# A change to a kernel

A Trainium2 kernel in raw Bass for eight cores. Each change is traced through the code before it is run; then its result is given, and at the end why.

## The inputs

From the reference program:

~~~python
kernel_name = 'mk_seq_postln_d1_jaxref_2048_d365c6'
~~~

The reference program's inputs, by name, type and shape, before any split over the cores:

~~~text
L0_attn_u: float32 [4, 4096, 2048]
L0_attn_A_factors: float32 [8, 2, 2]
L0_attn_W_b_rank: float32 [2048, 64]
L0_attn_W_b_state: float32 [64, 256]
L0_attn_W_c_rank: float32 [256, 64]
L0_attn_W_c_model: float32 [64, 2048]
L0_attn_D_vec: float32 [2048]
L0_ffn_gate_w: float32 [8192, 2048]
L0_ffn_gate_b: float32 [8192]
L0_ffn_val_w: float32 [8192, 2048]
L0_ffn_val_b: float32 [8192]
L0_ffn_out_w: float32 [2048, 8192]
L0_ffn_out_b: float32 [2048]
~~~

## The kernel

This version passes the check below. Parts that the changes do not touch are left out, as marked.

~~~python
import contextlib
import numpy as np
import ml_dtypes
import concourse.bass as bass
import concourse.mybir as mybir
from concourse.bass_utils import run_bass_kernel_spmd
F32 = mybir.dt.float32
BF16 = mybir.dt.bfloat16
FP8 = mybir.dt.float8e4
BF = ml_dtypes.bfloat16
AF = mybir.ActivationFunctionType
ALU = mybir.AluOpType
AX = mybir.AxisListType
NCORE = 8
TOK = 2048
DM = 2048
HID = 8192
NT = 16
NK = 16
NH = 64
NJ = 2 * NH
NA = 28
NVA = 25
NG = 4
NP = 4
INV_D = 1.0 / DM
INV_W = 1.0 / (DM * HID)
EPS = 1e-5
MAGIC = 12582912.0
NWS = 4
NWQ = 4
NOW = 4
NHS = 3
NHQ = 20
NZ = 6
(C_EPS, C_TG, C_TGN, C_TV, C_TVN, C_TO, C_TON, C_ISV, C_TOTG, C_TOTV,
 C_TOTO, C_ISO) = range(12)
G_, V_ = 0, 1
JOBS = [(G_, i) for i in range(NA)]
# ... lines 40 to 43 left out
VORDER = [i for m, i in JOBS if m == V_]
VAL_AT = [[] for _ in range(NJ)]
for _q in range(NH):
    VAL_AT[_q * NVA // NH].append(_q)
OWS = NA
OWQ = OWS + 50
OW_AT = [[] for _ in range(NJ + 1)]
# ... lines 51 to 53 left out
C_GXI = 16
C_MH = 32
C_S2 = 48
C_SH = 64
C_T = 80
NCOL = 112
def build_program(debug=False):
    nc = bass.Bass("TRN2", target_bir_lowering=False,
                   dynamic_dma_scratch_size=4096)
    def dram_in(name, shape, dt=F32):
        return nc.dram_tensor(name, shape, dt, kind="ExternalInput").ap()
    u_h = dram_in("u", [TOK, DM])
    ut_h = dram_in("ut", [NG, NP, 128, 2048])
    gw_h = dram_in("gw", [NH, 128, DM])
    vw_h = dram_in("vw", [NH, 128, DM])
    ow_h = dram_in("ow", [NH, 128, DM])
    gb_h = dram_in("gb", [128, NH])
    vb_h = dram_in("vb", [128, NH])
    ob_h = dram_in("ob", [128, DM])
    dv_h = dram_in("dv", [128, DM])
    wbr_h = dram_in("wbr", [128, 1024])
    wbs_h = dram_in("wbs", [64, 256])
    wcr_h = dram_in("wcr", [128, 128])
    wcm_h = dram_in("wcm", [64, DM])
    a_h = dram_in("afac", [64, 32])
    idf_h = dram_in("idf", [128, 128])
    idb_h = dram_in("idb", [128, 128], BF16)
    out_h = nc.dram_tensor("out", [TOK, DM], F32, kind="ExternalOutput").ap()
    scr_kind = "ExternalOutput" if debug else "Internal"
    x1_scr = nc.dram_tensor("x1_scr", [NT, 128, DM], F32, kind=scr_kind).ap()
    sg_scr = nc.dram_tensor("sg_scr", [NA, 128, TOK], F32, kind=scr_kind).ap()
    h_scr = nc.dram_tensor("h_scr", [NH, 128, TOK], F32, kind=scr_kind).ap()
    oq_scr = nc.dram_tensor("oq_scr", [4, 4, 128, 16, 512], FP8,
                            kind=scr_kind).ap()
    ctx = contextlib.ExitStack()
    def keep(name, shape, dt=F32):
        return ctx.enter_context(nc.sbuf_tensor(name, shape, dt))
    cols = keep("cols", [128, NCOL])
    idf = keep("idf_s", [128, 128])
    idb = keep("idb_s", [128, 128], BF16)
    ones = keep("ones", [128, 128])
    acc_w = [keep("acc_g", [128, NH]), keep("acc_v", [128, NH])]
    acc_o = keep("acc_o", [128, NH])
    gbc = keep("gbc", [128, NH])
    vbc = keep("vbc", [128, NH])
    a_bc = keep("a_bc", [64, 32])
    rs = keep("rs", [128, 8])
    zs = keep("zs", [128, 16])
    junk = [keep("junk%d" % i, [128, 2048], BF16) for i in range(2)]
    p12 = contextlib.ExitStack()
    def shared(name, shape, dt=F32):
        return p12.enter_context(nc.sbuf_tensor(name, shape, dt))
    X = shared("X", [128, NK, TOK], BF16)
    srow = shared("srow", [128, TOK])
    wst = [shared("wst%d" % i, [128, DM]) for i in range(NWS)]
    ph1 = contextlib.ExitStack()
    def first(name, shape, dt=F32):
        return ph1.enter_context(nc.sbuf_tensor(name, shape, dt))
    utb = [first("utb%d" % i, [128, 2048]) for i in range(NP)]
    ub = [first("ub%d" % i, [128, DM]) for i in range(3)]
    x1b = [first("x1b%d" % i, [128, DM]) for i in range(2)]
    xq = [first("xq%d" % i, [128, DM], BF16) for i in range(2)]
    dp1 = first("dp1", [128, DM])
    wcm = first("wcm_s", [64, DM])
    wbr = first("wbr_s", [128, 1024])
    gbx = [first("gbx%d" % i, [128, 128]) for i in range(2)]
    t1b = first("t1b", [64, 512])
    t2b = t1b
    gmat = first("gmat", [64, 64])
    ph1.close()
    ph2 = contextlib.ExitStack()
    def second(name, shape, dt=F32):
        return ph2.enter_context(nc.sbuf_tensor(name, shape, dt))
    wq = [second("wq%d" % i, [128, NK, 128], BF16) for i in range(NWQ)]
    sgnb = [second("sgnb%d" % i, [128, 2048], BF16) for i in range(2)]
    oqb = [second("oqb%d" % i, [128, 4, 2, 512], FP8) for i in range(2)]
    sg = [second("sg%d" % i, [128, TOK]) for i in range(2)]
    hb = [second("hb%d" % i, [128, TOK]) for i in range(2)]
    hmax = second("hmax", [128, TOK])
# ... lines 133 to 136 left out
    def third(name, shape, dt=F32):
        return ctx.enter_context(nc.sbuf_tensor(name, shape, dt))
# ... lines 139 to 149 left out
    btT = x1b[0][:, 1024:1152]
    wcr = x1b[0][:, 1152:1280]
    pA = ctx.enter_context(nc.psum_tensor("pA", [128, 2048], F32))
    pB = ctx.enter_context(nc.psum_tensor("pB", [128, 2048], F32))
    pset = [pA, pB]
    p_t1 = pB[:, 0:512]
    p_t2 = pB[:, 512:1024]
    p_y = pA
    p_tr = pB[:, 1024:2048].bitcast(BF16)
    def sem(name):
        return ctx.enter_context(nc.semaphore(name))
    def sems(name, n):
        return [sem("%s%d" % (name, i)) for i in range(n)]
    d_setup = sem("d_setup")
    d_ut = sems("d_ut", NP)
    d_u = sems("d_u", 3)
    d_w = sems("d_w", NWS)
    d_os = sems("d_os", 2)
    d_vs = sems("d_vs", 4)
    d_sg = sem("d_sg")
    st_sg = sems("st_sg", 2)
    d_ow = sems("d_ow", NOW)
    d_hs = sems("d_hs", NHS)
    d_x1 = sems("d_x1", NZ)
    d_ob = sem("d_ob")
    st_x1 = sems("st_x1", 2)
# ... lines 176 to 181 left out
    v_g = sem("v_g")
    v_t1 = sem("v_t1")
    v_t2 = sem("v_t2")
    v_sum = sem("v_sum")
    v_y = sem("v_y")
    v_x1 = sem("v_x1")
    v_xq = sem("v_xq")
    v_xt = sem("v_xt")
    v_srow = sem("v_srow")
    v_totg = sem("v_totg")
    v_thg = sem("v_thg")
# ... lines 193 to 206 left out
    v_z = sem("v_z")
    v_mean = sem("v_mean")
    v_out = sem("v_out")
    a_rs = sem("a_rs")
    a_abs = sem("a_abs")
    a_vabs = sem("a_vabs")
    a_wq = sem("a_wq")
    a_silu = sem("a_silu")
    a_oa = sem("a_oa")
    a_oq = sem("a_oq")
    a_zs = sem("a_zs")
    g_dp1 = sem("g_dp1")
    g_ud = sem("g_ud")
    g_x1 = sem("g_x1")
    p_btt = sem("p_btt")
    p_g = sem("p_g")
    p_t1s = sem("p_t1s")
    p_t2s = sem("p_t2s")
    p_ys = sem("p_ys")
    p_xt = sem("p_xt")
    p_totg = sem("p_totg")
    p_totv = sem("p_totv")
# ... lines 229 to 233 left out
    def col(i, n=1):
        return cols[:, i:i + n]
    def w_src(j):
        return (gw_h if JOBS[j][0] == G_ else vw_h)[JOBS[j][1], :, :]
    def slot_count(i, n):
        return 16 * (i // n + 1)
    NPA = NH
    def sp(e):
        e.dma_start(a_bc[:, :], a_h[:, :]).then_inc(d_setup, 16)
        e.dma_start(wbs, wbs_h[:, :]).then_inc(d_setup, 16)
        e.dma_start(wcr, wcr_h[:, :]).then_inc(d_setup, 16)
        e.dma_start(idf[:, :], idf_h[:, :]).then_inc(d_setup, 16)
        e.dma_start(wbr[:, :], wbr_h[:, :]).then_inc(d_setup, 16)
        e.dma_start(dp1[:, :], dv_h[:, :]).then_inc(d_setup, 16)
        e.dma_start(wcm[:, :], wcm_h[:, :]).then_inc(d_setup, 16)
        e.dma_start(idb[:, :], idb_h[:, :]).then_inc(d_setup, 16)
        e.dma_start(gbc[:, :], gb_h[:, :]).then_inc(d_setup, 16)
        e.dma_start(vbc[:, :], vb_h[:, :]).then_inc(d_setup, 16)
        def load_ut(b):
            for q in range(NP):
                if b >= 1:
                    e.wait_ge(p_t1s, b)
                e.dma_start(utb[q][:, :], ut_h[b, q, :, :]
                            ).then_inc(d_ut[q], 16)
        def load_u(s):
            if s >= 3:
                e.wait_ge(v_xq, s - 2)
            e.dma_start(ub[s % 3][:, :], u_h[s * 128:(s + 1) * 128, :]
                        ).then_inc(d_u[s % 3], 16)
        def store_x1(s):
            e.wait_ge(v_x1, s + 1)
            e.dma_start(x1_scr[s, :, :], x1b[s % 2][:, :]
                        ).then_inc(st_x1[s % 2], 16)
        def load_pa(j):
            if j >= NWS:
                e.wait_ge(a_abs, j - NWS + 1)
            e.dma_start(wst[j % NWS][:, :], gw_h[j, :, :]
                        ).then_inc(d_w[j % NWS], 16)
        load_ut(0)
        load_u(0)
        load_u(1)
        per = NPA // NT
        for s in range(NT):
            for j in range(s * per, (s + 1) * per):
                load_pa(j)
                if j % per == 3 and s + 2 < NT:
                    load_u(s + 2)
            if s % 4 == 1 and s // 4 + 1 < NG:
                load_ut(s // 4 + 1)
            if s >= 1:
                store_x1(s - 1)
        def load_w(j):
            if j < NWS:
                e.wait_ge(a_abs, NPA - NWS + j + 1)
            else:
                e.wait_ge(a_wq, j - NWS + 1)
            e.dma_start(wst[j % NWS][:, :], w_src(j)
                        ).then_inc(d_w[j % NWS], 16)
        def load_os(n):
            if n >= 2:
                if n - 2 < NH:
                    e.wait_ge(a_oa, n - 1)
                else:
                    e.wait_ge(a_oq, n - 2 - NH + 1)
            e.dma_start(os_[n % 2][:, :], ow_h[n % NH, :, :]
                        ).then_inc(d_os[n % 2], 16)
        def store_oq(b):
            e.wait_ge(v_oq, 2 * b + 2)
            r = (b % 8) * 2
            e.dma_start(
                oq_scr[:, b // 8, :, r:r + 2, :].rearrange("n p k d -> p n (k d)"),
                oqb[b % 2][:, :, :, :].rearrange("p n k d -> p n (k d)")
            ).then_inc(st_oq[b % 2], 16)
        def store_h(v):
            e.wait_ge(v_h, v + 1)
            e.dma_start(h_scr[VORDER[v], :, :], hb[v % 2][:, :]
                        ).then_inc(st_h[v % 2], 16)
        def load_vs(q):
            if q >= 4:
                e.wait_ge(a_vabs, q - 3)
            elif q == 3:
                e.wait_ge(st_x1[0], 16 * (NT // 2))
            e.dma_start(vst[q % 4][:, :], vw_h[q, :, :]
                        ).then_inc(d_vs[q % 4], 16)
        def store_sg(i):
            e.wait_ge(a_silu, i + 1)
            e.dma_start(sg_scr[i, :, :], sg[i % 2][:, :]
                        ).then_inc(st_sg[i % 2], 16)
        def load_sg(k):
            if k == 0:
                e.wait_ge(st_sg[0], 16 * (NA // 2))
                e.wait_ge(st_sg[1], 16 * (NA // 2))
            else:
                e.wait_ge(v_h, VORDER.index(k - 1) + 1)
            e.dma_start(sg[1][:, :], sg_scr[k, :, :]).then_inc(d_sg, 16)
        for j in range(NWS):
            load_w(j)
        e.wait_ge(g_ud, NT)
        e.wait_ge(v_y, NT)
        store_x1(NT - 1)
        e.wait_ge(v_xq, NT)
        for q in VAL_AT[0]:
            load_vs(q)
        for j in range(NWS, 7):
            load_w(j)
        oq_due, v_due = 0, 0
        for j in range(NJ):
# ... lines 341 to 363 left out
        def load_x1(g, t):
            n = 4 * g + t
            if n >= NZ:
                e.wait_ge(st_out[n % NZ], 16 * (n // NZ))
            e.dma_start(zb[n % NZ][:, :], x1_scr[n, :, :]
                        ).then_inc(d_x1[n % NZ], 16)
        def load_hs(q):
            if q >= NHS:
                e.wait_ge(v_hq, q - NHS + 1)
            g, c = q // 16, q % 16
            e.dma_start(hs[q % NHS][:, :, :],
                        h_scr[4 * c:4 * c + 4, :, g * 512:(g + 1) * 512]
                        .rearrange("k p t -> p k t")
                        ).then_inc(d_hs[q % NHS], 16)
        def load_ow(w):
            if w >= NOW:
                e.wait_ge(p_ch, 4 * (w - NOW) + 4)
            e.dma_start(owb[w % NOW][:, :, :], oq_scr[(w // 4) % 4, w % 4]
                        ).then_inc(d_ow[w % NOW], 16)
        def store_out(n):
            e.wait_ge(v_out, n + 1)
            e.dma_start(out_h[n * 128:(n + 1) * 128, :], zb[n % NZ][:, :]
                        ).then_inc(st_out[n % NZ], 16)
# ... lines 387 to 425 left out
    def pe(e):
        e.wait_ge(d_setup, 10 * 16)
        e.wait_ge(v_bfly, 1)
        e.transpose(p_t1[:, 0:64], bf0[:, 0:128], idf[0:64, 0:64])
# ... lines 430 to 434 left out
        e.matmul(p_t2[0:64, 0:64], btT[:, 64:128], wcr[:, 64:128],
                 start=False, stop=True).then_inc(p_g, 1)
        e.wait_ge(v_g, 1)
        def turn(s):
            e.wait_ge(v_xq, s + 1)
            if s >= 1:
                e.wait_ge(v_srow, s)
            for k in range(NK):
                e.transpose(p_tr[:, k * 128:(k + 1) * 128],
                                 xq[s % 2][:, k * 128:(k + 1) * 128],
                                 idb[:, :])
            e.transpose(p_t1[:, 0:128], gbx[s % 2][:, :], idf[:, :]
                        ).then_inc(p_xt, 1)
        for b in range(NG):
            if b >= 1:
                e.wait_ge(v_t1, b)
                e.wait_ge(v_srow, 4 * b - 2)
            for q in range(NP):
                e.wait_ge(d_ut[q], 16 * (b + 1))
                for k in range(4):
                    kt = q * 4 + k
                    mm = e.matmul(p_t1[0:64, :],
                                  wbr[:, kt * 64:(kt + 1) * 64],
                                  utb[q][:, k * 512:(k + 1) * 512],
                                  start=(kt == 0), stop=(kt == NK - 1))
            mm.then_inc(p_t1s, 1)
            e.wait_ge(v_t1, b + 1)
            e.matmul(p_t2[0:64, :], gmat[:, :], t1b[:, :], start=True,
                     stop=True).then_inc(p_t2s, 1)
            e.wait_ge(v_t2, b + 1)
            for t in range(4):
                s = 4 * b + t
                if s >= 1:
                    e.wait_ge(v_y, s)
                for c in range(4):
                    e.matmul(p_y[:, c * 512:(c + 1) * 512],
                             t2b[:, t * 128:(t + 1) * 128],
                             wcm[:, c * 512:(c + 1) * 512], start=True,
                             stop=True).then_inc(p_ys, 1)
                if s >= 2:
                    turn(s - 2)
        turn(NT - 2)
        turn(NT - 1)
        e.wait_ge(v_totg, 1)
        e.matmul(p_t2[:, 0:1], ones[:, :], col(C_TOTG), start=True,
                 stop=True).then_inc(p_totg, 1)
        for j in range(NJ):
            ps = pset[j % 2]
            e.wait_ge(v_wq, j + 1)
            if j == NVA:
                e.wait_ge(v_totv, 1)
                e.wait_ge(v_ev, j - 1)
                e.matmul(ps[:, 0:1], ones[:, :], col(C_TOTV), start=True,
                         stop=True).then_inc(p_totv, 1)
                e.wait_ge(v_thv, 1)
            elif j == OWQ:
                e.wait_ge(v_toto, 1)
                e.wait_ge(v_ev, j - 1)
                e.matmul(ps[:, 0:1], ones[:, :], col(C_TOTO), start=True,
                         stop=True).then_inc(p_toto, 1)
                e.wait_ge(v_tho, 1)
            elif j >= 2:
                e.wait_ge(v_ev, j - 1)
            elif j == 0:
                e.wait_ge(v_y, NT)
            else:
                e.wait_ge(v_srow, NT)
            for n in range(4):
                if j == 0:
                    e.wait_ge(v_xt, 4 * n + 4)
                for k in range(NK):
                    mm = e.matmul(ps[:, n * 512:(n + 1) * 512],
                                  wq[j % NWQ][:, k, :],
                                  X[:, k, n * 512:(n + 1) * 512],
                                  start=(k == 0), stop=(k == NK - 1))
            mm.then_inc(p_job, 1)
        e.wait_ge(v_habs, 1)
        for s in range(NT):
            mm = e.transpose(pA[:, s * 128:(s + 1) * 128],
                             hmax[:, s * 128:(s + 1) * 128], idf[:, :])
        mm.then_inc(p_mt, 1)
        e.wait_ge(v_bch, 1)
        for s in range(NT):
            mm = e.transpose(pB[:, s * 128:(s + 1) * 128],
                             sg[0][:, s * 128:(s + 1) * 128], idf[:, :])
        mm.then_inc(p_shrow, 1)
        e.wait_ge(v_shrow, 1)
        for g in range(NG):
            for n in range(4):
# ... lines 524 to 527 left out
                for c in range(16):
                    q = g * 16 + c
                    w = d * 4 + c // 4
                    if c % 4 == 0:
                        e.wait_ge(d_ow[w % NOW], slot_count(w, NOW))
                    if n == 0:
                        e.wait_ge(v_hq, q + 1)
                    for k in range(4):
                        kt = c * 4 + k
                        for t in range(4):
                            mm = e.matmul(
# ... lines 539 to 541 left out
                                start=(kt == 0), stop=(kt == NH - 1))
                    mm.then_inc(p_ch, 1)
    def dve(e):
        e.memset(col(C_EPS), float(EPS))
        e.memset(ones[:, :], 1.0)
        e.drain()
        e.engine_nop().then_inc(v_const, 1)
        e.wait_ge(d_setup, 10 * 16)
        e.tensor_copy(bf0, wbs)
        cur, nxt = bf0, bf1
        for lvl in range(8):
# ... lines 553 to 566 left out
            cur, nxt = nxt, cur
        e.drain()
        e.engine_nop().then_inc(v_bfly, 1)
        e.wait_ge(p_btt, 1)
        e.tensor_copy(btT, p_t1[:, 0:128]).then_inc(v_btt, 1)
        e.wait_ge(p_g, 1)
        e.tensor_copy(gmat[:, :], p_t2[0:64, 0:64]).then_inc(v_g, 1)
        def take_y(s):
            b, t = s // 4, s % 4
            if t == 0:
                e.wait_ge(p_t1s, b + 1)
                e.tensor_copy(t1b[:, :], p_t1[0:64, :]).then_inc(v_t1, 1)
                e.wait_ge(p_t2s, b + 1)
                e.tensor_copy(t2b[:, :], p_t2[0:64, :]).then_inc(v_t2, 1)
            e.wait_ge(g_ud, s + 1)
            for c in range(4):
                e.wait_ge(p_ys, 4 * s + c + 1)
                op = e.scalar_tensor_tensor(
                    ub[s % 3][:, c * 512:(c + 1) * 512],
                    p_y[:, c * 512:(c + 1) * 512], 1.0,
                    ub[s % 3][:, c * 512:(c + 1) * 512], ALU.mult, ALU.add,
                    accum_out=rs[:, 4 * (s % 2) + c:4 * (s % 2) + c + 1])
            op.then_inc(v_y, 1)
            e.drain()
            nm = col(C_T + s % 2)
            e.tensor_reduce(nm, rs[:, 4 * (s % 2):4 * (s % 2) + 4], AX.X,
                            ALU.add)
            e.drain()
            e.tensor_single_scalar(nm, nm, -INV_D, ALU.mult
                                   ).then_inc(v_sum, 1)
        def finish_x(s):
            nm, rc = col(C_T + s % 2), col(C_T + 6 + s % 2)
            mx, sc = col(C_T + 8), col(C_T + 9)
            xb, zt = x1b[s % 2], ub[s % 3]
            e.wait_ge(a_rs, s + 1)
            if s >= 2:
                e.wait_ge(st_x1[s % 2], 16 * (s // 2))
            e.tensor_scalar(xb[:, :], zt[:, :], nm, rc, ALU.add, ALU.mult
                            ).then_inc(v_x1, 1)
            e.drain()
            e.tensor_reduce(mx, xb[:, :], AX.X, ALU.max,
                            apply_absolute_value=True)
            e.drain()
            e.tensor_scalar(col(C_GXI + s), mx, 1e-5, 1.0 / 127.0, ALU.max,
                            ALU.mult)
            e.drain()
            e.reciprocal(sc, col(C_GXI + s))
            e.drain()
            e.tensor_scalar(zt[:, :], xb[:, :], sc, MAGIC, ALU.mult, ALU.add)
            e.drain()
            if s >= 2:
                e.wait_ge(p_xt, s - 1)
            e.tensor_single_scalar(xq[s % 2][:, :], zt[:, :], MAGIC,
                                   ALU.subtract)
            e.tensor_copy(gbx[s % 2][:, :], col(C_GXI + s)
                          .to_broadcast([128, 128])).then_inc(v_xq, 1)
        def put_xt(s):
            e.wait_ge(p_xt, s + 1)
            e.tensor_copy(X[:, :, s * 128:(s + 1) * 128],
                          p_tr.rearrange("p (k t) -> p k t", t=128)
                          ).then_inc(v_xt, 1)
            e.tensor_copy(srow[:, s * 128:(s + 1) * 128], p_t1[:, 0:128]
                          ).then_inc(v_srow, 1)
        for s in range(NT):
            take_y(s)
            if s >= 1:
                finish_x(s - 1)
            if s >= 2:
                put_xt(s - 2)
        finish_x(NT - 1)
        put_xt(NT - 2)
        put_xt(NT - 1)
        def threshold(base, total):
            e.tensor_scalar(col(base), total, INV_W, 1e-5, ALU.mult, ALU.max)
            e.drain()
            e.tensor_single_scalar(col(base + 1), col(base), -0.5, ALU.mult)
            e.tensor_single_scalar(col(base), col(base), 0.5, ALU.mult)
            e.drain()
        e.wait_ge(a_abs, NPA)
        e.tensor_reduce(col(C_TOTG), acc_w[0][:, :], AX.X, ALU.add
                        ).then_inc(v_totg, 1)
# ... lines 648 to 650 left out
        def value_sums():
            e.wait_ge(a_vabs, NH)
            e.tensor_reduce(col(C_TOTV), acc_w[1][:, :], AX.X, ALU.add
                            ).then_inc(v_totv, 1)
            e.wait_ge(p_totv, 1)
            threshold(C_TV, pset[NVA % 2][:, 0:1])
            e.engine_nop().then_inc(v_thv, 1)
            e.reciprocal(col(C_ISV), col(C_TV))
            e.drain()
            e.tensor_single_scalar(vbc[:, :], vbc[:, :], col(C_ISV), ALU.mult)
        e.wait_ge(st_x1[1], 16 * (NT // 2))
        e.wait_ge(st_x1[0], 16 * (NT // 2))
        e.memset(hmax[:, :], 0.0)
        e.memset(hmin[:, :], 0.0)
        def sum_signs(j):
            e.wait_ge(a_wq, j + 1)
            w = wq[j % NWQ][:, :, :].rearrange("p k h -> p (k h)")
            e.tensor_tensor(w, w, sgnb[j % 2][:, :], ALU.add
                            ).then_inc(v_wq, 1)
        def sum_oq(c):
            e.wait_ge(a_oq, c + 1)
            q = oqb[c // 2 % 2][:, :, c % 2, :]
            e.tensor_tensor(q, q, junk[c % 2][:, :]
                            .rearrange("p (n d) -> p n d", d=512), ALU.add,
                            saturate=False).then_inc(v_oq, 1)
        def out_w_sums():
            e.wait_ge(a_oa, NH)
            e.tensor_reduce(col(C_TOTO), acc_o[:, :], AX.X, ALU.add
                            ).then_inc(v_toto, 1)
            e.wait_ge(p_toto, 1)
            threshold(C_TO, pset[OWQ % 2][:, 0:1])
            e.engine_nop().then_inc(v_tho, 1)
# ... lines 683 to 685 left out
        for j in range(NJ):
# ... lines 687 to 699 left out
            if mat == G_:
# ... lines 701 to 703 left out
                e.tensor_tensor(sg[b][:, :], ps[:, :], srow[:, :],
                                ALU.mult).then_inc(v_ev, 1)
            else:
                h = hb[v % 2]
# ... lines 708 to 728 left out
        e.scalar_tensor_tensor(hmax[:, :], hmin[:, :], -1.0, hmax[:, :],
                               ALU.mult, ALU.max).then_inc(v_habs, 1)
        e.wait_ge(p_mt, 1)
        mh, s2, sh = col(C_MH, NT), col(C_S2, NT), col(C_SH, NT)
        e.tensor_reduce(mh, pA[:, :].rearrange("p (s t) -> p s t", t=128),
                        AX.X, ALU.max).then_inc(v_mh, 1)
        e.drain()
        e.tensor_scalar(mh, mh, col(C_TV), 1e-5, ALU.mult, ALU.max)
# ... lines 737 to 747 left out
        e.wait_ge(p_shrow, 1)
        e.tensor_copy(shrow[:, :], pB[:, :]).then_inc(v_shrow, 1)
        e.drain()
        def round_h(q):
            g = q // 16
            e.wait_ge(d_hs[q % NHS], slot_count(q, NHS))
            e.tensor_tensor(hs[q % NHS][:, :, :], hs[q % NHS][:, :, :],
                            shrow[:, g * 512:(g + 1) * 512].unsqueeze(1)
# ... lines 756 to 806 left out
    def act(e):
        def rstd(out, var):
            e.drain()
            e.activation(out, var, AF.Ln, bias=col(C_EPS), scale=INV_D)
            e.drain()
            return e.activation(out, out, AF.Exp, scale=-0.5)
        e.wait_ge(v_const, 1)
        per = NPA // NT
        for s in range(NT):
            for j in range(s * per, (s + 1) * per):
                e.wait_ge(d_w[j % NWS], slot_count(j, NWS))
                if j >= 2:
                    e.wait_ge(a_abs, j - 1)
                if s >= 1 and j == s * per:
                    e.wait_ge(a_rs, s)
                e.activation(junk[j % 2][:, :], wst[j % NWS][:, :], AF.Abs,
                             accum_out=acc_w[0][:, j:j + 1]
                             ).then_inc(a_abs, 1)
            e.wait_ge(v_sum, s + 1)
            var = col(C_T + 4 + s % 2)
            e.wait_ge(a_abs, (s + 1) * per - 1)
            e.activation(junk[0][:, :], ub[s % 3][:, :], AF.Square,
                         bias=col(C_T + s % 2), accum_out=var)
            rstd(col(C_T + 6 + s % 2), var).then_inc(a_rs, 1)
        e.wait_ge(v_thg, 1)
        def signs(j):
            th = C_TG if JOBS[j][0] == G_ else C_TV
            if JOBS[j] == (V_, NA):
                e.wait_ge(v_thv, 1)
            e.wait_ge(d_w[j % NWS], slot_count(NPA + j, NWS))
            if j >= NWQ:
                e.wait_ge(p_job, j - NWQ + 1)
            e.activation(wq[j % NWQ][:, :, :].rearrange("p k h -> p (k h)"),
                         wst[j % NWS][:, :], AF.Sign, bias=col(th))
            if j >= 2:
                e.wait_ge(v_wq, j - 1)
            e.activation(sgnb[j % 2][:, :], wst[j % NWS][:, :], AF.Sign,
                         bias=col(th + 1)).then_inc(a_wq, 1)
        def sum_ow(n):
            e.wait_ge(d_os[n % 2], slot_count(n, 2))
            if n < 2:
                e.wait_ge(a_vabs, NH)
            else:
                e.wait_ge(a_oa, n - 1)
            e.activation(junk[n % 2][:, :], os_[n % 2][:, :], AF.Abs,
                         accum_out=acc_o[:, n:n + 1]).then_inc(a_oa, 1)
        def round_ow(n):
            c = n - NH
            b = c // 2
            e.wait_ge(d_os[n % 2], slot_count(n, 2))
            if c == 0:
                e.wait_ge(v_tho, 1)
# ... lines 859 to 870 left out
        for j in range(NJ):
            if j + 3 < NJ:
                signs(j + 3)
            for q in VAL_AT[j]:
                e.wait_ge(d_vs[q % 4], slot_count(q, 4))
                if q < 2:
                    e.wait_ge(a_abs, NPA)
                    e.wait_ge(a_rs, NT)
                else:
                    e.wait_ge(a_vabs, q - 1)
# ... lines 881 to 895 left out
        for g in range(NG):
            e.wait_ge(v_mean, g + 1)
            for t in range(4):
                s = 4 * g + t
                var = col(C_T + 16 + t)
                if s < 2:
                    e.wait_ge(v_oq, NH)
                else:
                    e.wait_ge(a_zs, s - 1)
                e.activation(junk[s % 2][:, :], zb[s % NZ][:, :], AF.Square,
                             bias=col(C_T + 12 + t), accum_out=var)
                rstd(col(C_T + 20 + t), var).then_inc(a_zs, 1)
    def pool(e):
        e.wait_ge(d_setup, 10 * 16)
        e.tensor_single_scalar(dp1[:, :], dp1[:, :], 1.0, ALU.add
                               ).then_inc(g_dp1, 1)
        e.wait_ge(g_dp1, 1)
        for s in range(NT):
            e.wait_ge(d_u[s % 3], slot_count(s, 3))
            e.tensor_tensor(ub[s % 3][:, :], ub[s % 3][:, :], dp1[:, :],
                            ALU.mult).then_inc(g_ud, 1)
        e.wait_ge(d_ob, 16)
        for s in range(NT):
            e.wait_ge(d_x1[s % NZ], slot_count(s, NZ))
            e.tensor_tensor(zb[s % NZ][:, :], zb[s % NZ][:, :], obb[:, :],
                            ALU.add).then_inc(g_x1, 1)
    with nc.Block() as block:
        @block.sync
        def _(eng):
            sp(eng)
        @block.tensor
        def _(eng):
            pe(eng)
        @block.vector
        def _(eng):
            dve(eng)
        @block.scalar
        def _(eng):
            act(eng)
        @block.gpsimd
        def _(eng):
            pool(eng)
    ctx.close()
    return nc
_NC_CACHE = None
def kernel(L0_attn_u, L0_attn_A_factors, L0_attn_W_b_rank, L0_attn_W_b_state,
# ... lines 942 to 945 left out
    def f32(x):
        return np.asarray(x, dtype=np.float32)
    def c(x):
        return np.ascontiguousarray(x)
    u = c(f32(L0_attn_u).reshape(-1, DM))
    def hid_tiles(w):
        return c(w.reshape(NH, 128, NK, 128).transpose(0, 3, 2, 1)
                 .reshape(NH, 128, DM))
    shared = dict(
        gw=hid_tiles(f32(L0_ffn_gate_w)),
        vw=hid_tiles(f32(L0_ffn_val_w)),
        ow=c(f32(L0_ffn_out_w).T).reshape(NH, 128, DM),
        gb=c(f32(L0_ffn_gate_b).reshape(NH, 128).T),
        vb=c(f32(L0_ffn_val_b).reshape(NH, 128).T),
        ob=c(np.broadcast_to(f32(L0_ffn_out_b).reshape(1, DM), (128, DM))),
        dv=c(np.broadcast_to(f32(L0_attn_D_vec).reshape(1, DM), (128, DM))),
        wbr=c(f32(L0_attn_W_b_rank).reshape(16, 128, 64).transpose(1, 0, 2)
              .reshape(128, 1024)),
        wbs=c(f32(L0_attn_W_b_state)),
        wcr=c(f32(L0_attn_W_c_rank).reshape(2, 128, 64).transpose(1, 0, 2)
              .reshape(128, 128)),
        wcm=c(f32(L0_attn_W_c_model)),
        afac=c(np.broadcast_to(f32(L0_attn_A_factors).reshape(1, 32),
                               (64, 32))),
        idf=np.eye(128, dtype=np.float32),
        idb=np.eye(128, dtype=np.float32).astype(BF),
    )
    if _NC_CACHE is None:
        _NC_CACHE = build_program()
    in_maps = []
    for i in range(NCORE):
        uc = c(u[i * TOK:(i + 1) * TOK, :])
        ut = c(uc.reshape(NG, 512, NP, 4, 128).transpose(0, 2, 4, 3, 1)
               .reshape(NG, NP, 128, 2048))
        in_maps.append(dict(u=uc, ut=ut, **shared))
    res = run_bass_kernel_spmd(_NC_CACHE, in_maps, core_ids=list(range(NCORE)))
    out = np.concatenate(
        [np.asarray(r["out"], dtype=np.float32) for r in res.results], axis=0)
    return out.reshape(4, 4096, DM)
~~~

## The check

Each version is built for the chip and then run in the instruction-level simulator with its race detector on. The run must end, and the outputs must be finite and agree with the reference within bounds. A version can fail by a data race, a semaphore race, a deadlock, NaN or inf, wrong values, a read of memory that it has not written, or a refusal by the build. The simulator fills memory that was never written with NaN and refuses most reads of bytes that still belong to an earlier tile.

## Change 1, to the kernel above

~~~diff
--- before.py
+++ after.py
@@ -22,7 +22,9 @@
 NA = 28
 NVA = 25
 NG = 4
-NP = 4
+UT = 256
+NU = TOK // UT
+NAB = 3
 INV_D = 1.0 / DM
 INV_W = 1.0 / (DM * HID)
 EPS = 1e-5
@@ -62,15 +64,14 @@
                    dynamic_dma_scratch_size=4096)
     def dram_in(name, shape, dt=F32):
         return nc.dram_tensor(name, shape, dt, kind="ExternalInput").ap()
-    u_h = dram_in("u", [TOK, DM])
-    ut_h = dram_in("ut", [NG, NP, 128, 2048])
+    ut_h = dram_in("ut", [NU, 2, 128, 8 * UT])
     gw_h = dram_in("gw", [NH, 128, DM])
     vw_h = dram_in("vw", [NH, 128, DM])
     ow_h = dram_in("ow", [NH, 128, DM])
     gb_h = dram_in("gb", [128, NH])
     vb_h = dram_in("vb", [128, NH])
     ob_h = dram_in("ob", [128, DM])
-    dv_h = dram_in("dv", [128, DM])
+    dv_h = dram_in("dv", [128, NK])
     wbr_h = dram_in("wbr", [128, 1024])
     wbs_h = dram_in("wbs", [64, 256])
     wcr_h = dram_in("wcr", [128, 128])
@@ -97,7 +98,7 @@
     gbc = keep("gbc", [128, NH])
     vbc = keep("vbc", [128, NH])
     a_bc = keep("a_bc", [64, 32])
-    rs = keep("rs", [128, 8])
+    rs = keep("rs", [128, 2])
     zs = keep("zs", [128, 16])
     junk = [keep("junk%d" % i, [128, 2048], BF16) for i in range(2)]
     p12 = contextlib.ExitStack()
@@ -109,17 +110,18 @@
     ph1 = contextlib.ExitStack()
     def first(name, shape, dt=F32):
         return ph1.enter_context(nc.sbuf_tensor(name, shape, dt))
-    utb = [first("utb%d" % i, [128, 2048]) for i in range(NP)]
-    ub = [first("ub%d" % i, [128, DM]) for i in range(3)]
+    utb = [first("utb%d" % i, [128, 8, UT]) for i in range(4)]
+    ub = [first("ub%d" % i, [128, DM]) for i in range(2)]
     x1b = [first("x1b%d" % i, [128, DM]) for i in range(2)]
     xq = [first("xq%d" % i, [128, DM], BF16) for i in range(2)]
-    dp1 = first("dp1", [128, DM])
+    dgm = first("dgm", [128, NK, 128])
     wcm = first("wcm_s", [64, DM])
     wbr = first("wbr_s", [128, 1024])
     gbx = [first("gbx%d" % i, [128, 128]) for i in range(2)]
-    t1b = first("t1b", [64, 512])
-    t2b = t1b
+    t1b = [first("t1b%d" % i, [64, UT]) for i in range(2)]
+    t2b = [first("t2b%d" % i, [64, UT]) for i in range(2)]
     gmat = first("gmat", [64, 64])
+    dvc = first("dvc", [128, NK])
     ph1.close()
     ph2 = contextlib.ExitStack()
     def second(name, shape, dt=F32):
@@ -154,15 +156,15 @@
     pset = [pA, pB]
     p_t1 = pB[:, 0:512]
     p_t2 = pB[:, 512:1024]
-    p_y = pA
+    p_y_ = pA
+    p_sr = pB[:, 768:896]
     p_tr = pB[:, 1024:2048].bitcast(BF16)
     def sem(name):
         return ctx.enter_context(nc.semaphore(name))
     def sems(name, n):
         return [sem("%s%d" % (name, i)) for i in range(n)]
     d_setup = sem("d_setup")
-    d_ut = sems("d_ut", NP)
-    d_u = sems("d_u", 3)
+    d_ut = sems("d_ut", 4)
     d_w = sems("d_w", NWS)
     d_os = sems("d_os", 2)
     d_vs = sems("d_vs", 4)
@@ -183,7 +185,7 @@
     v_t1 = sem("v_t1")
     v_t2 = sem("v_t2")
     v_sum = sem("v_sum")
-    v_y = sem("v_y")
+    v_dgm = sem("v_dgm")
     v_x1 = sem("v_x1")
     v_xq = sem("v_xq")
     v_xt = sem("v_xt")
@@ -207,6 +209,7 @@
     v_z = sem("v_z")
     v_mean = sem("v_mean")
     v_out = sem("v_out")
+    a_z = sem("a_z")
     a_rs = sem("a_rs")
     a_abs = sem("a_abs")
     a_vabs = sem("a_vabs")
@@ -215,14 +218,12 @@
     a_oa = sem("a_oa")
     a_oq = sem("a_oq")
     a_zs = sem("a_zs")
-    g_dp1 = sem("g_dp1")
-    g_ud = sem("g_ud")
     g_x1 = sem("g_x1")
     p_btt = sem("p_btt")
     p_g = sem("p_g")
     p_t1s = sem("p_t1s")
     p_t2s = sem("p_t2s")
-    p_ys = sem("p_ys")
+    p_y = sem("p_y")
     p_xt = sem("p_xt")
     p_totg = sem("p_totg")
     p_totv = sem("p_totv")
@@ -243,23 +244,19 @@
         e.dma_start(wbs, wbs_h[:, :]).then_inc(d_setup, 16)
         e.dma_start(wcr, wcr_h[:, :]).then_inc(d_setup, 16)
         e.dma_start(idf[:, :], idf_h[:, :]).then_inc(d_setup, 16)
+        e.dma_start(dvc[:, :], dv_h[:, :]).then_inc(d_setup, 16)
         e.dma_start(wbr[:, :], wbr_h[:, :]).then_inc(d_setup, 16)
-        e.dma_start(dp1[:, :], dv_h[:, :]).then_inc(d_setup, 16)
         e.dma_start(wcm[:, :], wcm_h[:, :]).then_inc(d_setup, 16)
         e.dma_start(idb[:, :], idb_h[:, :]).then_inc(d_setup, 16)
         e.dma_start(gbc[:, :], gb_h[:, :]).then_inc(d_setup, 16)
         e.dma_start(vbc[:, :], vb_h[:, :]).then_inc(d_setup, 16)
         def load_ut(b):
-            for q in range(NP):
-                if b >= 1:
-                    e.wait_ge(p_t1s, b)
-                e.dma_start(utb[q][:, :], ut_h[b, q, :, :]
-                            ).then_inc(d_ut[q], 16)
-        def load_u(s):
-            if s >= 3:
-                e.wait_ge(v_xq, s - 2)
-            e.dma_start(ub[s % 3][:, :], u_h[s * 128:(s + 1) * 128, :]
-                        ).then_inc(d_u[s % 3], 16)
+            if b >= 2:
+                e.wait_ge(p_y, 2 * (b - 2) + 2)
+            for q in range(2):
+                i = b % 2 * 2 + q
+                e.dma_start(utb[i][:, :, :].rearrange("p k t -> p (k t)"),
+                            ut_h[b, q, :, :]).then_inc(d_ut[i], 16)
         def store_x1(s):
             e.wait_ge(v_x1, s + 1)
             e.dma_start(x1_scr[s, :, :], x1b[s % 2][:, :]
@@ -267,26 +264,23 @@
         def load_pa(j):
             if j >= NWS:
                 e.wait_ge(a_abs, j - NWS + 1)
-            e.dma_start(wst[j % NWS][:, :], gw_h[j, :, :]
+            e.dma_start(wst[j % NWS][:, :], gw_h[(j + NWS) % NH, :, :]
                         ).then_inc(d_w[j % NWS], 16)
         load_ut(0)
-        load_u(0)
-        load_u(1)
-        per = NPA // NT
+        load_ut(1)
         for s in range(NT):
-            for j in range(s * per, (s + 1) * per):
+            for j in range(s * NAB, (s + 1) * NAB):
                 load_pa(j)
-                if j % per == 3 and s + 2 < NT:
-                    load_u(s + 2)
-            if s % 4 == 1 and s // 4 + 1 < NG:
-                load_ut(s // 4 + 1)
+            if s % 2 == 1 and s // 2 + 2 < NU:
+                load_ut(s // 2 + 2)
             if s >= 1:
                 store_x1(s - 1)
+        for j in range(NT * NAB, NPA):
+            load_pa(j)
+            if j == NT * NAB:
+                store_x1(NT - 1)
         def load_w(j):
-            if j < NWS:
-                e.wait_ge(a_abs, NPA - NWS + j + 1)
-            else:
-                e.wait_ge(a_wq, j - NWS + 1)
+            e.wait_ge(a_wq, j - NWS + 1)
             e.dma_start(wst[j % NWS][:, :], w_src(j)
                         ).then_inc(d_w[j % NWS], 16)
         def load_os(n):
@@ -311,8 +305,6 @@
         def load_vs(q):
             if q >= 4:
                 e.wait_ge(a_vabs, q - 3)
-            elif q == 3:
-                e.wait_ge(st_x1[0], 16 * (NT // 2))
             e.dma_start(vst[q % 4][:, :], vw_h[q, :, :]
                         ).then_inc(d_vs[q % 4], 16)
         def store_sg(i):
@@ -326,12 +318,11 @@
             else:
                 e.wait_ge(v_h, VORDER.index(k - 1) + 1)
             e.dma_start(sg[1][:, :], sg_scr[k, :, :]).then_inc(d_sg, 16)
-        for j in range(NWS):
-            load_w(j)
-        e.wait_ge(g_ud, NT)
-        e.wait_ge(v_y, NT)
-        store_x1(NT - 1)
+        e.wait_ge(p_y, NT)
         e.wait_ge(v_xq, NT)
+        e.wait_ge(p_xt, NT)
+        for i in range(2):
+            e.wait_ge(st_x1[i], 16 * (NT // 2))
         for q in VAL_AT[0]:
             load_vs(q)
         for j in range(NWS, 7):
@@ -443,36 +434,58 @@
                 e.transpose(p_tr[:, k * 128:(k + 1) * 128],
                                  xq[s % 2][:, k * 128:(k + 1) * 128],
                                  idb[:, :])
-            e.transpose(p_t1[:, 0:128], gbx[s % 2][:, :], idf[:, :]
+            e.transpose(p_sr, gbx[s % 2][:, :], idf[:, :]
                         ).then_inc(p_xt, 1)
-        for b in range(NG):
+        def rank(b):
             if b >= 1:
-                e.wait_ge(v_t1, b)
-                e.wait_ge(v_srow, 4 * b - 2)
-            for q in range(NP):
-                e.wait_ge(d_ut[q], 16 * (b + 1))
-                for k in range(4):
-                    kt = q * 4 + k
-                    mm = e.matmul(p_t1[0:64, :],
-                                  wbr[:, kt * 64:(kt + 1) * 64],
-                                  utb[q][:, k * 512:(k + 1) * 512],
-                                  start=(kt == 0), stop=(kt == NK - 1))
+                e.wait_ge(v_t2, b)
+            for kt in range(NK):
+                i = b % 2 * 2 + kt // 8
+                if kt % 8 == 0:
+                    e.wait_ge(d_ut[i], 16 * (b // 2 + 1))
+                mm = e.matmul(p_t1[0:64, 0:UT],
+                              wbr[:, kt * 64:(kt + 1) * 64],
+                              utb[i][:, kt % 8, :],
+                              start=(kt == 0), stop=(kt == NK - 1))
             mm.then_inc(p_t1s, 1)
+        def state(b):
             e.wait_ge(v_t1, b + 1)
-            e.matmul(p_t2[0:64, :], gmat[:, :], t1b[:, :], start=True,
-                     stop=True).then_inc(p_t2s, 1)
-            e.wait_ge(v_t2, b + 1)
-            for t in range(4):
-                s = 4 * b + t
-                if s >= 1:
-                    e.wait_ge(v_y, s)
-                for c in range(4):
-                    e.matmul(p_y[:, c * 512:(c + 1) * 512],
-                             t2b[:, t * 128:(t + 1) * 128],
-                             wcm[:, c * 512:(c + 1) * 512], start=True,
-                             stop=True).then_inc(p_ys, 1)
-                if s >= 2:
-                    turn(s - 2)
+            if b >= 1:
+                e.wait_ge(v_srow, max(2 * b - 3, 0))
+            e.matmul(p_t2[0:64, 0:UT], gmat[:, :], t1b[b % 2][:, :],
+                     start=True, stop=True).then_inc(p_t2s, 1)
+        def model(s):
+            b, t = s // 2, s % 2
+            tok = slice(t * 128, (t + 1) * 128)
+            if t == 0:
+                e.wait_ge(v_t2, b + 1)
+            if s == 0:
+                e.wait_ge(v_dgm, 1)
+            else:
+                e.wait_ge(a_z, s)
+            for c in range(4):
+                e.matmul(p_y_[:, c * 512:(c + 1) * 512], t2b[b % 2][:, tok],
+                         wcm[:, c * 512:(c + 1) * 512], start=True,
+                         stop=False)
+                for k in range(4 * c, 4 * c + 4):
+                    mm = e.matmul(p_y_[:, k * 128:(k + 1) * 128],
+                                  utb[b % 2 * 2 + k // 8][:, k % 8, tok],
+                                  dgm[:, k, :], start=False,
+                                  stop=(k == 4 * c + 3))
+            mm.then_inc(p_y, 1)
+        rank(0)
+        state(0)
+        for b in range(NU):
+            model(2 * b)
+            if b >= 1:
+                turn(2 * b - 2)
+            if b + 1 < NU:
+                rank(b + 1)
+            model(2 * b + 1)
+            if b + 1 < NU:
+                state(b + 1)
+            if b >= 1:
+                turn(2 * b - 1)
         turn(NT - 2)
         turn(NT - 1)
         e.wait_ge(v_totg, 1)
@@ -496,7 +509,7 @@
             elif j >= 2:
                 e.wait_ge(v_ev, j - 1)
             elif j == 0:
-                e.wait_ge(v_y, NT)
+                e.wait_ge(a_z, NT)
             else:
                 e.wait_ge(v_srow, NT)
             for n in range(4):
@@ -571,33 +584,22 @@
         e.tensor_copy(btT, p_t1[:, 0:128]).then_inc(v_btt, 1)
         e.wait_ge(p_g, 1)
         e.tensor_copy(gmat[:, :], p_t2[0:64, 0:64]).then_inc(v_g, 1)
-        def take_y(s):
-            b, t = s // 4, s % 4
-            if t == 0:
-                e.wait_ge(p_t1s, b + 1)
-                e.tensor_copy(t1b[:, :], p_t1[0:64, :]).then_inc(v_t1, 1)
-                e.wait_ge(p_t2s, b + 1)
-                e.tensor_copy(t2b[:, :], p_t2[0:64, :]).then_inc(v_t2, 1)
-            e.wait_ge(g_ud, s + 1)
-            for c in range(4):
-                e.wait_ge(p_ys, 4 * s + c + 1)
-                op = e.scalar_tensor_tensor(
-                    ub[s % 3][:, c * 512:(c + 1) * 512],
-                    p_y[:, c * 512:(c + 1) * 512], 1.0,
-                    ub[s % 3][:, c * 512:(c + 1) * 512], ALU.mult, ALU.add,
-                    accum_out=rs[:, 4 * (s % 2) + c:4 * (s % 2) + c + 1])
-            op.then_inc(v_y, 1)
-            e.drain()
-            nm = col(C_T + s % 2)
-            e.tensor_reduce(nm, rs[:, 4 * (s % 2):4 * (s % 2) + 4], AX.X,
-                            ALU.add)
-            e.drain()
-            e.tensor_single_scalar(nm, nm, -INV_D, ALU.mult
-                                   ).then_inc(v_sum, 1)
+        def take_t1(b):
+            e.wait_ge(p_t1s, b + 1)
+            e.tensor_copy(t1b[b % 2][:, :], p_t1[0:64, 0:UT]
+                          ).then_inc(v_t1, 1)
+        def take_t2(b):
+            e.wait_ge(p_t2s, b + 1)
+            e.tensor_copy(t2b[b % 2][:, :], p_t2[0:64, 0:UT]
+                          ).then_inc(v_t2, 1)
+        def mean_x(s):
+            e.wait_ge(a_z, s + 1)
+            e.tensor_single_scalar(col(C_T + s % 2), rs[:, s % 2:s % 2 + 1],
+                                   -INV_D, ALU.mult).then_inc(v_sum, 1)
         def finish_x(s):
             nm, rc = col(C_T + s % 2), col(C_T + 6 + s % 2)
             mx, sc = col(C_T + 8), col(C_T + 9)
-            xb, zt = x1b[s % 2], ub[s % 3]
+            xb, zt = x1b[s % 2], ub[s % 2]
             e.wait_ge(a_rs, s + 1)
             if s >= 2:
                 e.wait_ge(st_x1[s % 2], 16 * (s // 2))
@@ -625,15 +627,25 @@
             e.tensor_copy(X[:, :, s * 128:(s + 1) * 128],
                           p_tr.rearrange("p (k t) -> p k t", t=128)
                           ).then_inc(v_xt, 1)
-            e.tensor_copy(srow[:, s * 128:(s + 1) * 128], p_t1[:, 0:128]
+            e.tensor_copy(srow[:, s * 128:(s + 1) * 128], p_sr
                           ).then_inc(v_srow, 1)
+        e.tensor_single_scalar(dvc[:, :], dvc[:, :], 1.0, ALU.add)
+        e.drain()
+        for k in range(NK):
+            op = e.tensor_single_scalar(dgm[:, k, :], idf[:, :],
+                                        dvc[:, k:k + 1], ALU.mult)
+        op.then_inc(v_dgm, 1)
+        take_t1(0)
+        take_t2(0)
         for s in range(NT):
-            take_y(s)
-            if s >= 1:
-                finish_x(s - 1)
+            mean_x(s)
+            if s % 2 == 0 and s // 2 + 1 < NU:
+                take_t1(s // 2 + 1)
+            if s % 2 == 1 and s // 2 + 1 < NU:
+                take_t2(s // 2 + 1)
+            finish_x(s)
             if s >= 2:
                 put_xt(s - 2)
-        finish_x(NT - 1)
         put_xt(NT - 2)
         put_xt(NT - 1)
         def threshold(base, total):
@@ -811,29 +823,37 @@
             e.drain()
             return e.activation(out, out, AF.Exp, scale=-0.5)
         e.wait_ge(v_const, 1)
-        per = NPA // NT
+        def sum_gw(j):
+            e.wait_ge(d_w[j % NWS], slot_count(j, NWS))
+            if j >= 2:
+                e.wait_ge(a_abs, j - 1)
+            e.activation(junk[j % 2][:, :], wst[j % NWS][:, :], AF.Abs,
+                         accum_out=acc_w[0][:, j:j + 1]).then_inc(a_abs, 1)
         for s in range(NT):
-            for j in range(s * per, (s + 1) * per):
-                e.wait_ge(d_w[j % NWS], slot_count(j, NWS))
-                if j >= 2:
-                    e.wait_ge(a_abs, j - 1)
-                if s >= 1 and j == s * per:
-                    e.wait_ge(a_rs, s)
-                e.activation(junk[j % 2][:, :], wst[j % NWS][:, :], AF.Abs,
-                             accum_out=acc_w[0][:, j:j + 1]
-                             ).then_inc(a_abs, 1)
+            sum_gw(NAB * s)
+            e.wait_ge(p_y, s + 1)
+            if s >= 2:
+                e.wait_ge(v_xq, s - 1)
+            e.activation(ub[s % 2][:, :], p_y_[:, :], AF.Identity,
+                         accum_out=rs[:, s % 2:s % 2 + 1]).then_inc(a_z, 1)
+            for j in range(NAB * s + 1, NAB * s + NAB):
+                sum_gw(j)
             e.wait_ge(v_sum, s + 1)
+            e.wait_ge(a_z, s + 1)
+            e.wait_ge(a_abs, NAB * s + NAB)
             var = col(C_T + 4 + s % 2)
-            e.wait_ge(a_abs, (s + 1) * per - 1)
-            e.activation(junk[0][:, :], ub[s % 3][:, :], AF.Square,
+            e.activation(junk[0][:, :], ub[s % 2][:, :], AF.Square,
                          bias=col(C_T + s % 2), accum_out=var)
             rstd(col(C_T + 6 + s % 2), var).then_inc(a_rs, 1)
+        e.wait_ge(a_rs, NT)
+        for j in range(NT * NAB, NPA):
+            sum_gw(j)
         e.wait_ge(v_thg, 1)
         def signs(j):
             th = C_TG if JOBS[j][0] == G_ else C_TV
             if JOBS[j] == (V_, NA):
                 e.wait_ge(v_thv, 1)
-            e.wait_ge(d_w[j % NWS], slot_count(NPA + j, NWS))
+            e.wait_ge(d_w[j % NWS], slot_count(NPA + j - NWS, NWS))
             if j >= NWQ:
                 e.wait_ge(p_job, j - NWQ + 1)
             e.activation(wq[j % NWQ][:, :, :].rearrange("p k h -> p (k h)"),
@@ -906,14 +926,6 @@
                              bias=col(C_T + 12 + t), accum_out=var)
                 rstd(col(C_T + 20 + t), var).then_inc(a_zs, 1)
     def pool(e):
-        e.wait_ge(d_setup, 10 * 16)
-        e.tensor_single_scalar(dp1[:, :], dp1[:, :], 1.0, ALU.add
-                               ).then_inc(g_dp1, 1)
-        e.wait_ge(g_dp1, 1)
-        for s in range(NT):
-            e.wait_ge(d_u[s % 3], slot_count(s, 3))
-            e.tensor_tensor(ub[s % 3][:, :], ub[s % 3][:, :], dp1[:, :],
-                            ALU.mult).then_inc(g_ud, 1)
         e.wait_ge(d_ob, 16)
         for s in range(NT):
             e.wait_ge(d_x1[s % NZ], slot_count(s, NZ))
@@ -958,7 +970,7 @@
         gb=c(f32(L0_ffn_gate_b).reshape(NH, 128).T),
         vb=c(f32(L0_ffn_val_b).reshape(NH, 128).T),
         ob=c(np.broadcast_to(f32(L0_ffn_out_b).reshape(1, DM), (128, DM))),
-        dv=c(np.broadcast_to(f32(L0_attn_D_vec).reshape(1, DM), (128, DM))),
+        dv=c(f32(L0_attn_D_vec).reshape(NK, 128).T),
         wbr=c(f32(L0_attn_W_b_rank).reshape(16, 128, 64).transpose(1, 0, 2)
               .reshape(128, 1024)),
         wbs=c(f32(L0_attn_W_b_state)),
@@ -975,9 +987,9 @@
     in_maps = []
     for i in range(NCORE):
         uc = c(u[i * TOK:(i + 1) * TOK, :])
-        ut = c(uc.reshape(NG, 512, NP, 4, 128).transpose(0, 2, 4, 3, 1)
-               .reshape(NG, NP, 128, 2048))
-        in_maps.append(dict(u=uc, ut=ut, **shared))
+        ut = c(uc.reshape(NU, UT, 2, 8, 128).transpose(0, 2, 4, 3, 1)
+               .reshape(NU, 2, 128, 8 * UT))
+        in_maps.append(dict(ut=ut, **shared))
     res = run_bass_kernel_spmd(_NC_CACHE, in_maps, core_ids=list(range(NCORE)))
     out = np.concatenate(
         [np.asarray(r["out"], dtype=np.float32) for r in res.results], axis=0)
~~~

### Trace

1. Diff in order.
 - Constants: NP is removed; UT=256, NU=8, NAB=3 are added. Input `u` is gone, `ut` becomes [8,2,128,2048], `dv` becomes [128,16].
 - SBUF: `rs` is [128,2], `utb` four [128,8,256], `ub` two, `dgm` replaces `dp1`, `t1b`/`t2b` are pairs, `dvc` is new.
 - PSUM: `p_y_`=pA (banks 0-3), `p_t1` bank 4, `p_t2` bank 5 columns 0-511 of that bank. `p_sr = pB[:, 768:896]` is new in bank 5, columns 256-383. `p_tr` is banks 6-7.
 - Semaphores: d_u, v_y, g_dp1, g_ud and p_ys go; v_dgm, a_z and p_y come.
 - SP: new `load_ut`, rotated `load_pa`, shortened `load_w`, new waits before `load_vs`.
 - PE: rank/state/model/turn. DVE: take_t1/take_t2/mean_x. ACT: `sum_gw` and an Identity evacuation. Pool loses its first loop. Host layouts follow.

2. Setup and layout. The d_setup increments are a_bc, wbs, wcr, idf, dvc, wbr, wcm, idb, gbc, vbc: ten, matching `10 * 16`. The host array is [NU,2,128,8,UT], so slot q, block k holds feature (8q+k)*128+p, agreeing with `utb[i][:, kt % 8, :]` and `dv` reshaped (NK,128).T. `dgm[:,k,:]` is idf times 1+d, so lhsT.T @ rhs gives u*(1+d) for tokens by features. It is written before v_dgm, which `model(0)` waits on. Values agree.

3. Accumulation in pA. Per bank c, one 512-column matmul has start=True, then four 128-column matmuls have start=False. The Trainium skill says the first flag clears the bank's bits and sets those it writes, so the later ones add. No other group opens in that bank. `model(s)` waits a_z >= s, and ACT reads pA only after p_y >= s+1. This closes on those two waits.

4. utb reuse. `load_ut(b)` waits p_y >= 2(b-2)+2. For b=2: p_y >= 2, after models 0 and 1 and the earlier rank(0). For b=7: p_y >= 12, after models 10 and 11. d_ut targets are 16*(b//2+1), 64 for b=6 and 7, with four loads per slot. Closed.

5. Weight rotation. `load_pa` j=60..63 loads gw (j+4)%64 = 0..3 into slots 0..3, the first four gate jobs. `signs(0)` waits slot_count(60,4)=256, sixteen loads in slot 0; `signs(4)` waits 272, reached by `load_w(4)` after a_wq >= 1. Every row is still summed once, in another order. Closed.

6. ACT buffers. Does removal of the a_rs wait before the next Abs expose junk[0]? Square(s) writes junk[0] after a_abs >= 3s+3. `rstd` begins with `e.drain()`, and the skill's PSUM page says drain waits for the engine to go idle, so Abs 3s+3 comes after Square. Identity(s) writes ub[s%2] after v_xq >= s-1, the end of finish_x(s-2); that also covers rs[s%2] and the older nm. Square waits v_sum and a_z. Closed.

7. Does anything wait in a ring? Middle trip b=3 on PE: model(6), turn(4), rank(4), model(7), state(4), turn(5). state(4) needs v_t1 >= 5, from DVE trip 6 after a_z >= 7, and v_srow >= 5, from put_xt(4) on trip 6 after turn(4). model(8) needs v_t2 >= 5, from trip 7 after a_z >= 8, which needs p_y >= 8 and v_xq >= 6. finish_x(7) waits p_xt >= 6, put_xt(5) the same, both from turn(5), already ahead on PE. SP at s=7 waits p_y >= 8 for load_ut(5), then store_x1(6). The last trip b=7 skips rank and state. No cycle.

8. Reused SBUF. Before vst loads, SP waits p_y, v_xq, p_xt all at 16 and both st_x1 at 128. These cover readers of wcm, wbr, gbx, t2b, dgm, ub and x1b. `signs(0)` waits v_thg, which DVE signals after put_xt(15), hence after all PE models. The phase-1 total shrinks. The declarations between lines 133 and 149 are partly unseen and not judged.

9. Bank 4: only `p_t1`. `rank(b)` waits v_t2 >= b, and take_t2(b-1) is after take_t1(b-1) on DVE. Closed.

10. Bank 5 now has two users: `p_t2[0:64, 0:UT]` and `p_sr`. First direction: does state(b) write while DVE reads p_sr? Turns issued before state(b) go up to 2b-4, and `e.wait_ge(v_srow, max(2 * b - 3, 0))` demands put_xt(2b-4). For b=4 that is v_srow >= 5, covering turn(4). Closed.

11. Second direction: does a turn write p_sr while DVE reads p_t2? After state(b+1), PE runs turn(2b-1) at once. Take b=1: state(2), then turn(1). turn(1) waits v_xq >= 2 (finish_x(1), DVE trip 1) and v_srow >= 1 (put_xt(0), trip 2). take_t2(2) is on DVE trip 3, after mean_x(3). Neither wait reaches it, and v_t2 >= 3 is not awaited until model(4), after turn(1). The transpose into `p_sr` is therefore not held behind the read of `p_t2`.

12. Is it ordered the other way, read after transpose? take_t2(2) waits p_t2s >= 3, incremented by state(2), before turn(1). Ahead of it DVE has waited a_z >= 4, which through ACT gives p_y >= 4 (model(3)) and v_xq >= 2. Its last p_xt wait was p_xt >= 1, in finish_x(2) and put_xt(0). `e.wait_ge(p_xt, s - 1)` with s=3, which asks for turn(1), comes in finish_x(3), after take_t2(2). Nothing orders the pair. It repeats for b=1..6; with b=6, state(7)/turn(11) against take_t2(7) on trip 13.

13. What does it touch? The read is bank 5, partitions 0-63, columns 0-255; the write is bank 5, all 128 partitions, columns 256-383. No byte overlaps. The skill's PSUM page says a TensorE write and a VectorE read of one bank and quadrant collide even at disjoint columns, and that guarding must be by bank and quadrant, not by address. Under likely timing, ACT's 2048-column evacuation delays the read past the short turn, so values may well be right. The order is still a matter of timing only.

14. turn(2b-2) follows model(2b), whose v_t2 >= b+1 covers the earlier read. Consecutive turns wait v_srow >= s. The total at `p_t2[:, 0:1]` follows v_totg, after put_xt(15). These close.

15. Weighing: arithmetic, counts and progress hold on the printed lines. The one fault is step 11's unordered pair in bank 5, first met at turn(1) against take_t2(2). The forecast is a PSUM bank race; the doubt is whether the detector counts disjoint columns whose timing may not overlap.

Verdict before the run: it fails with a data race (chance of passing: 34 in 100).

### Result

The version failed with a data race.

~~~text
PsumBankConflict: PSUM bank conflict (core 0): DVE READ(pB) and the earlier PE WRITE(pB) both use PSUM bank 5, partitions 0-31, and nothing orders them: the earlier instruction is PE instruction #169 and engine DVE is only synchronized with PE instructions through #152.
Prior Instruction I-1687 :  PE Matmult out=[dt.float32@pB_set+768:[[2048, 128], [1, 128]]] in=[dt.float32@idf_s_set:[[128, 128], [1, 128]], dt.float32@gbx1_set:[[128, 128], [1, 128]]] start_tensor_calc=True stop_tensor_calc=True is_transpose=True tile_size=(128, 128) tile_position=(0, 0)  update:S[p_xt]++1
Current Instruction I-15198 : DVE TensorCopy out=[dt.float32@t2b0_set:[[256, 64], [1, 256]]] in=[dt.float32@pB_set+512:[[2048, 64], [1, 256]]]  update:S[v_t2]++1
~~~

## Trying a fix

Step 11 found this: `gbx1` into `pB` 768 is turn(1), PE #169; the `t2b0` read from `pB` 512 is take_t2(2), and DVE is synchronized only through #152. Each odd turn must wait for the read of the preceding state(b+1), so v_t2 >= b+2.

~~~diff
--- before.py
+++ after.py
@@ -486,4 +486,5 @@
                 state(b + 1)
             if b >= 1:
+                e.wait_ge(v_t2, min(b + 2, NU))
                 turn(2 * b - 1)
         turn(NT - 2)
~~~

For b=1..6 the wait places turn(2b-1) after take_t2(b+1); for b=7 it asks for 8, already waited for. The risk is a deadlock, but take_t2(b+1) stands before finish_x(2b+1), the first DVE wait for that turn, and earlier p_xt waits end at turn(2b-2). Even turns and state writes already have v_t2 and v_srow. A later fault in buffers declared on left-out lines could still show. Chance of passing: 83 in 100.

The patched version passed the check.

The run confirms the pair and the order, in the simulator; the patched version was not run on a chip. The patch cures the fault. "Each odd turn" is too wide: turn(13) and turn(15) follow no new state, and at b=7 the wait repeats one already met. It gives up the overlap of the `p_tr` transposes with the `p_t2` read; a wait just before the transpose into `p_sr` would keep it.

## Why change 1 failed

The deciding rule, from the message and the Trainium skill's PSUM page, is that two engines on one bank and quadrant need an order even at disjoint columns. Before the change the row transpose wrote bank 4, and PE waited `e.wait_ge(v_t2, b + 1)` straight after the state matmul. A run on the chip could go wrong: that page reports PSUM_COLLISION and wrong reads when such accesses overlap. Whether they overlap in this kernel's timing is not run.

The trace in hindsight. Steps 10 to 13 decided it, and they hold: step 11 names the pair, step 12 shows that DVE's wait on p_xt does not order it, and step 13 applies the rule by bank.

Step 13's "delays the read past the short turn" is a guess about timing; the message does call the PE write the earlier one, which fits it, but no run on a chip shows it. Step 8 leaves the declarations at the left-out lines unjudged.

The result settles the closing doubt: the detector does count disjoint columns of one bank, and it asks for an order, whatever the timing. The patched version passed, and no second fault was named.

To carry over. When a PSUM result is moved into a bank that another engine reads, check that every two accesses by different engines to one bank and quadrant are ordered, one way or the other, disjoint columns included, especially where two PE steps are now issued back to back. Checking by whole bank is the simpler form of the same rule.
